# A change to a kernel

A Trainium2 kernel in raw Bass. Each change is traced through the code before it is run; then its result is given, and at the end why.

## The inputs

From the reference program:

~~~python
kernel_name = 'mk_macaron_d1_jaxref_r4_37a46c'
_drawn_inputs = setup_inputs
def setup_inputs(seed: int=0):
    np.random.seed(seed)
    _w = jnp.asarray
    def _L0_attn_setup():
        import jax, jax.numpy as jnp
        import numpy as np
        H = 16
        def _split_heads(t):
            B, N, D = t.shape
            return t.reshape(B, N, H, D // H).transpose(0, 2, 1, 3)
        key = jax.random.key(seed)
        ks = jax.random.split(key, 9)
        B, N, D = (4, 1024, 256)
        mk = lambda k, shape: jax.random.normal(k, shape, dtype=jnp.float32) * 0.02
        return {'x': jax.random.normal(ks[0], (B, N, D), dtype=jnp.float32), 'Wq': mk(ks[1], (D, D)), 'bq': mk(ks[2], (D,)), 'Wk': mk(ks[3], (D, D)), 'bk': mk(ks[4], (D,)), 'Wv': mk(ks[5], (D, D)), 'bv': mk(ks[6], (D,)), 'Wo': mk(ks[7], (D, D)), 'bo': mk(ks[8], (D,))}
    _L0_attn_in = _L0_attn_setup()
    def _L0_ffn_setup():
        import jax, jax.numpy as jnp
        import numpy as np
        E = 8
        K = 2
        CF = 1.25
        key = jax.random.key(seed)
        kx, kr, kg, ku, kd = jax.random.split(key, 5)
        D, F = (256, 1024)
        x = jax.random.normal(kx, (4, 512, D), dtype=jnp.float32)
        router_w = 0.02 * jax.random.normal(kr, (E, D), dtype=jnp.float32)
        wg = jax.random.normal(kg, (E, D, F), dtype=jnp.float32) / np.sqrt(D)
        wu = jax.random.normal(ku, (E, D, F), dtype=jnp.float32) / np.sqrt(D)
        wd = jax.random.normal(kd, (E, F, D), dtype=jnp.float32) / np.sqrt(F)
        return {'x': x, 'router_w': router_w, 'wg': wg, 'wu': wu, 'wd': wd}
    _L0_ffn_in = _L0_ffn_setup()
    _d = {'L0_attn_x': _L0_attn_in['x'], 'L0_attn_Wq': _L0_attn_in['Wq'], 'L0_attn_bq': _L0_attn_in['bq'], 'L0_attn_Wk': _L0_attn_in['Wk'], 'L0_attn_bk': _L0_attn_in['bk'], 'L0_attn_Wv': _L0_attn_in['Wv'], 'L0_attn_bv': _L0_attn_in['bv'], 'L0_attn_Wo': _L0_attn_in['Wo'], 'L0_attn_bo': _L0_attn_in['bo'], 'L0_ffn_router_w': _L0_ffn_in['router_w'], 'L0_ffn_wg': _L0_ffn_in['wg'], 'L0_ffn_wu': _L0_ffn_in['wu'], 'L0_ffn_wd': _L0_ffn_in['wd']}
    _x0 = _d['L0_attn_x']
    _d['L0_attn_x'] = jax.random.normal(jax.random.fold_in(jax.random.key(seed), 1), (4, 2048, 256), dtype=_x0.dtype)
    del _x0
    return _d
def setup_inputs(seed=0):
    import zlib
    import numpy as np
    out = dict(_drawn_inputs(seed))
    spreads = {}
    factors = {'L0_attn_Wq': 26.057,
     'L0_attn_bq': 200.0,
     'L0_attn_Wv': 8.0,
     'L0_attn_bv': 5.917,
     'L0_attn_Wo': 6.276}
    for name, (base, spread) in spreads.items():
        noise = np.random.default_rng([zlib.crc32(name.encode()), seed]).standard_normal(out[name].shape)
        drawn = base * np.exp(spread * noise) if base else spread * noise
        out[name] = jnp.asarray(drawn.astype(out[name].dtype))
    for name, factor in factors.items():
        out[name] = (out[name] * factor).astype(out[name].dtype)
    return out
~~~

## The kernel

This version passes the check below. Parts that the changes do not touch are left out, as marked.

~~~python
import concourse.bass as bass
from concourse import mybir
from contextlib import ExitStack
from collections import namedtuple
def macaron_block(nc, x, wq, bq, wv, bv, wo, bo, router_w, wg, wu, wd, out):
    f32, f16, b16, i32, u32, i16 = (mybir.dt.float32, mybir.dt.float16, mybir.dt.bfloat16,
                               mybir.dt.int32, mybir.dt.uint32, mybir.dt.int16)
    ALU, ACT, AX = mybir.AluOpType, mybir.ActivationFunctionType, mybir.AxisListType
    add, sub, mult = ALU.add, ALU.subtract, ALU.mult
    P = 128
    B, SEQ, D = x.shape
    N = B * SEQ
    E, _, F = wg.shape
    C = int(1.25 * N / E)
    NT = N // P
    KD = D // P
    FT = F // P
    H = 16
    DH = D // H
    HS = float((DH ** 0.5) ** -0.25)
    QTOP = 2.0 ** 14
    BT = SEQ // P
    QUADS = BT // 4
    ST = C // P
    CH = 4
# ... lines 26 to 31 stand in the diff
    TC = NT // G4
    LT = 8
    LP = NT // LT
    EPS = 1e-5
    XSCALE = 2.0 ** 10
    WTOP = 13
    LOOP_STEPS = 56
    HSHIFT = 2.0 ** -39
    ROUNDS = 5
    RADIX = 8
    HALF_BITS = 15
    LOWS = 1 << HALF_BITS
    CUTS = RADIX - 1
    BY_DVE = 5
    NEVER = float(1 << 20)
    ONE = 1 << 23
    ROUND = 1.5 * 2.0 ** 23
    HALF = (P - 1) / 2
    xf = x.rearrange("b n d -> (b n) d")
    of = out.rearrange("b n d -> (b n) d")
    x_v = xf.rearrange("(t p) d -> p t d", p=P)
    o_v = of.rearrange("(t p) d -> p t d", p=P)
    ctx = ExitStack()
    with ctx:
        def sb(name, shape, dt):
            return ctx.enter_context(nc.sbuf_tensor(name, shape, dt))
        def sem(name):
            return ctx.enter_context(nc.semaphore(name))
        bank = [ctx.enter_context(nc.psum_tensor(f"bank{i}", [P, 512], f32)) for i in range(8)]
        RW = D + E
        rows_d = nc.dram_tensor("rows_d", [N, RW], f32, kind="Internal").ap()
        x1_d = nc.dram_tensor("x1_d", [N, D], f32, kind="Internal").ap()
        rows_v = rows_d[:, 0:D].rearrange("(t p) c -> p t c", p=P)
        weights_v = rows_d[:, D:RW].rearrange("(c g p) w -> p g c w", p=P, g=G4)
        x1_v = x1_d.rearrange("(t p) d -> p t d", p=P)
        xs = sb("xs", [P, NT, D], f32)
        flat = xs[:, :, :].rearrange("p t d -> p (t d)")
        hcols = FT * C
        hid = flat[:, 0:hcols].bitcast(f16).rearrange("p (a f c) -> p a f c", a=2, f=FT)
        stage = flat[:, hcols:hcols + ST * D].rearrange("p (s d) -> p s d", s=ST)
# ... lines 72 to 88 left out
        slot_b = sb("slot_b", [P, ST], f32)
# ... lines 90 to 124 left out
        hot_b = sb("hot_b", [P, 2, LT, ST], b16)
        hot_v = sb("hot_v", [P, 2, LT, 2, ST], b16)
        id_next = sb("id_next", [P, ST], u32)
        id_cur = sb("id_cur", [P, ST], u32)
        w_next = sb("w_next", [P, ST], f32)
        w_tmp = sb("w_tmp", [P, ST], f32)
        w_fac = sb("w_fac", [P, ST], f32)
# ... lines 132 to 137 left out
        wdn = sb("w16_d", [P, 2, FT, D], f16)
# ... lines 139 to 142 left out
        gat_w = sb("gat", [P, ST, RW], f32)
        gat = gat_w[:, :, :].rearrange("p s c -> p (s c)").bitcast(f16).rearrange("p (s c) -> p s c", s=ST)
        xT = sb("xT", [P, 2 * KD, C], f16)
# ... lines 146 to 149 left out
        act_s = unit_buf[:, 0:2 * CW].rearrange("p (b c) -> p b c", b=2)
        h32 = unit_buf[:, 2 * CW:(2 + HB) * CW].rearrange("p (b c) -> p b c", b=HB)
# ... lines 152 to 165 left out
        qb = gat[:, :, :].rearrange("p s c -> p (s c)")[:, 0:4 * G4 * D].bitcast(f32).rearrange(
            "p (b t d) -> p b t d", b=2, t=G4)
        ekb = xT[:, :, :].rearrange("p k c -> p (k c)")[:, 0:4 * G4 * D].bitcast(f32).rearrange(
# ... lines 169 to 184 left out
        s_const = sem("constants_ready")
        s_rwld = sem("router_loaded")
        s_boot = sem("boot_steps_dve")
        s_boota = sem("boot_steps_act")
        s_bootpe = sem("boot_steps_pe")
        s_gstep = sem("pool_const_steps")
        s_bootx = sem("boot_scale_steps")
        s_passed = sem("waits_passed")
        s_atw = sem("attention_loaded")
        def ffn_sems(p):
            names = ("loaded kept stat_ready rstd_ready xn_ready hi_ready lo_ready stored0 stored1 turned turned_ok cent_ready "
                     "logit_ready logit_out dstep ex_ready w_ready wt_turned masked signed parts_ready counted cuts_ready ranked "
                     "offset_ready slots_ready back_turned hot_a_ready hot_b_ready hot_v_ready piece_used ids_ready "
                     "raw_g raw_u raw_d amax_ready amax_all scales_ready gu_hi gu_lo d_hi d_lo cur_ready "
                     "g_ready u_ready s_ready h32_ready hhi_ready h_ready d_ready d_out landed added "
                     "wfac_ready").split()
            first = E * "ab".index(p)
            scaled = "ab".index(p)
            only_first = ("loaded", "amax_ready", "amax_all")
            return namedtuple("FfnSems", names + ["first", "scaled"])(
                *(None if scaled and n in only_first else sem(f"{n}_{p}") for n in names), first, scaled)
        class Chain:
            def __init__(self, eng, sm):
                self.eng, self.sm, self.base, self.n = eng, sm, 0, 0
            def mark(self, ins):
                self.n += 1
                return ins.then_inc(self.sm, 1)
            def wait(self):
                self.eng.wait_ge(self.sm, self.base + self.n)
            def step(self, ins):
                self.mark(ins)
                self.wait()
            def enter(self, i, per):
                self.start, self.per = self.base + self.n, per
                self.base, self.n = self.start + i * per, 0
# ... lines 220 to 227 stand in the diff
        at = namedtuple("AttentionSems", at_names)(*(sem(f"at_{n}") for n in at_names))
        x1_first = sem("at_x1_first")
        xt_in = [sem(f"at_rows_turned{r}") for r in range(2)]
        qt_in = [sem(f"at_queries_turned{r}") for r in range(2)]
        block = ctx.enter_context(nc.Block())
        bank16 = [b[:, :].bitcast(f16) for b in bank]
        def settle(eng):
            eng.sem_inc(s_passed, 1)
        def scales(ch, v, a, s, inv):
            ch.step(v.tensor_scalar_max(s, a, 2.0 ** -20))
            ch.step(v.tensor_scalar(s.bitcast(i32), s.bitcast(i32), 0x7F800000, None, ALU.bitwise_and))
            ch.step(v.tensor_scalar(s.bitcast(i32), s.bitcast(i32), -1.0, float((254 + WTOP) * ONE), mult, add))
            ch.step(v.tensor_scalar(inv.bitcast(i32), s.bitcast(i32), -1.0, float(254 * ONE), mult, add))
        def raw_src(n):
            pick = (lambda w: w[n:n + 1, :, :]) if isinstance(n, int) else (lambda w: w[bass.ds(n, 1), :, :])
            return [pick(wg).rearrange("o (k p) f -> p (o k) f", p=P),
                    pick(wu).rearrange("o (k p) f -> p (o k) f", p=P),
                    pick(wd).rearrange("o (j p) d -> p (o j) d", p=P)]
        raw_dst = [raw[0].rearrange("p (k f) -> p k f", k=KD),
                   raw[1].rearrange("p (k f) -> p k f", k=KD),
                   raw[2].rearrange("p (j d) -> p j d", j=FT)]
        def halves(m, h):
            if m < 2:
                r = raw_dst[m][:, :, h * F // 2:(h + 1) * F // 2]
                w = wgu[m][:, :, :, h * F // 2:(h + 1) * F // 2]
            else:
                r = raw_dst[2][:, h * FT // 2:(h + 1) * FT // 2, :]
                w = wdn[:, :, h * FT // 2:(h + 1) * FT // 2, :]
            return r, w[:, 0], w[:, 1]
        def bc(ap, axis, n):
            ap = ap.unsqueeze(axis)
            shape = list(ap.shape)
            shape[axis] = n
            return ap.to_broadcast(shape)
        def col(ap, i, n=1):
            return ap[:, i:i + n] if isinstance(i, int) else ap[:, bass.ds(i, n)]
# ... lines 264 to 266 left out
        def tiles(ap, t, n):
            return ap[:, t:t + n] if isinstance(t, int) else ap[:, bass.ds(t, n)]
# ... lines 269 to 304 left out
        def _(pool):
# ... lines 306 to 308 left out
            for m in (ident, ident16):
                gs.mark(pool.affine_select(out=m[:, :], in_=m[:, :], compare_op=ALU.not_equal, fill=1.0, base=0,
                                           pattern=[[-1, P]], channel_multiplier=1))
            for S in sems:
                for sm, n in ((S.stored0, 16), (S.stored1, 16), (S.turned_ok, 2), (S.lo_ready, 2), (S.logit_out, 1),
                              (S.s_ready, 2), (S.h32_ready, 2), (S.h_ready, HB), (S.d_out, 2), (S.d_ready, 1),
                              (S.piece_used, 2)):
                    pool.sem_inc(sm, n)
            pool.sem_inc(at.x2, 2)
            small = dict(allow_small_or_imprecise_dtypes=True)
            gs.mark(pool.iota(edesc[:, :], [[-1, E]], base=E, channel_multiplier=0, **small))
            gs.step(pool.memset(mhalf[:, :], -0.5))
            gs.mark(pool.iota(slot_a[:, :, :], [[1, P], [0, LT]], base=0, channel_multiplier=0, **small))
            gs.mark(pool.iota(slot_b[:, :], [[P, ST]], base=P, channel_multiplier=0, **small))
            gs.mark(pool.iota(val[:, :, 0], [[1, NT]], base=1, channel_multiplier=0, **small))
            gs.mark(pool.iota(val[:, :, 1], [[0, NT]], base=0, channel_multiplier=1, **small))
            gs.mark(pool.memset(ones_sq[:, :], 1.0))
            for r in range(ROUNDS):
                gs.mark(pool.iota(cuts_at[:, r, 0:CUTS], [[RADIX ** (ROUNDS - 1 - r), CUTS]],
                                  base=RADIX ** (ROUNDS - 1 - r), channel_multiplier=0, **small))
            gs.step(pool.memset(cuts_at[:, :, CUTS:], 0.0))
            gs.mark(pool.tensor_scalar(cuts_at[:, :, BY_DVE:CUTS], cuts_at[:, :, BY_DVE:CUTS], 0.5, None, sub))
            pool.wait_ge(s_boot, 2)
            for k in range(CUTS):
                gs.mark(pool.tensor_scalar(enough[:, k, :], sel8[:, :], float(C) - (0 if k < BY_DVE else N / 2) - NEVER,
                                           NEVER, mult, add))
            for m, weight in enumerate((1.0, -0.5)):
                gs.mark(pool.tensor_scalar(sel16[:, m, :], sel8[:, :], weight, None, mult))
            gs.step(pool.affine_select(out=before_e[:, :], in_=same_e[:, :], compare_op=ALU.is_gt, fill=0.0, base=0,
                                       pattern=[[1, P]], channel_multiplier=-1))
            pool.sem_inc(s_const, 1)
            def list_piece(S, n, i):
                r, at = i % 2, slice(i * LT, (i + 1) * LT)
                pool.wait_ge(S.hot_b_ready, LP * n + i + 1)
                pool.tensor_tensor(hot_v[:, r], bc(hot_b[:, r], 2, 2), bc(val[:, at, :], 3, ST), mult).then_inc(S.hot_v_ready, 1)
# ... lines 344 to 354 stand in the diff
                        list_piece(S, e + 1, i)
                    gather(S, e + 1)
                for s in range(ST):
                    pool.wait_ge(S.d_out, ST * e + s + 1 + 2)
                    settle(pool)
                    pool.indirect_dma_start(
                        out=dst, out_offset=bass.IndirectOffsetOnAxis(ap=id_cur[:, s:s + 1], axis=0),
                        in_=stage[:, s, :], in_offset=None, bounds_check=N - 1, compute_op=add).then_inc(S.added, 16)
                pool.wait_ge(S.added, 16 * ST * e + 16 * ST)
                pool.sem_inc(S.landed, 1)
            def ffn(S, dst, head, beside):
                def power(q, r):
                    pool.wait_ge(S.stat_ready, q + 1)
                    pool.tensor_tensor(rstd[:, r, :], rstd[:, r, :], mhalf[:, :], ALU.pow).then_inc(S.rstd_ready, 1)
                def low(q, r):
                    pool.wait_ge(S.hi_ready, q + 1)
                    pool.tensor_tensor(rows[:, r, :, D:2 * D], xn[:, r, :, :], rows[:, r, :, 0:D],
                                       sub).then_inc(S.lo_ready, 1)
                def step(i, beside):
                    power(2 * i + 1, 1)
                    low(2 * i, 0)
                    beside(2 * i)
                    power(2 * i + 2, 0)
                    low(2 * i + 1, 1)
                    beside(2 * i + 1)
                power(0, 0)
                beside(-1)
                for i in range(head):
                    step(i, beside)
                with pool.Fori(head, STEPS - 1) as i:
                    step(i, nothing)
                power(2 * STEPS - 1, 1)
                low(2 * STEPS - 2, 0)
                low(2 * STEPS - 1, 1)
                for stored in (S.stored0, S.stored1):
                    pool.wait_ge(stored, 16 + 16 * STEPS + (16 * G4 if stored is S.stored0 else 0))
                gather(S, 0)
                pool.wait_ge(S.kept, 16 * (1 if S is sems[0] else B * QUADS))
# ... lines 393 to 422 left out
                        keys_low(*now)
                        queries_low(*now)
            ffn(sems[0], x1_d, 0, nothing)
            batches(pool, body)
            ffn(sems[1], of, 4, nothing)
        @block.sync
        def _(sp):
            sp.dma_start(rw8[:, :], router_w).then_inc(s_rwld, 16)
            sp.dma_start(wq32[:, :, :], wq.rearrange("(k p) d -> p k d", p=P)).then_inc(s_rwld, 16)
            sp.dma_start(bq32[:, :], bq.unsqueeze(0).to_broadcast([2, D])).then_inc(s_rwld, 16)
            def pair(ap, i):
                return col(ap, i * PAIR, PAIR)
            def store_rows(S, i):
                for b in range(2):
                    sp.wait_ge(S.lo_ready, 2 * i + b + 1 + 2)
                    sp.dma_start(col(rows_v, i * PAIR + b * G4, G4), rows32[:, b]).then_inc((S.stored0, S.stored1)[b], 16)
            def load_x(loaded, src_v, i):
                sp.dma_start(pair(xs, i), pair(src_v, i)).then_inc(loaded, 16)
            def load_quad(loaded, src_v, q):
                sp.dma_start(col(xs, q * G4, G4), col(src_v, q * G4, G4)).then_inc(loaded, 16)
            def ffn_in(S, src_v):
                load_quad(S.loaded, src_v, 0)
                sp.wait_ge(S.loaded, 16)
                load_quad(S.loaded, src_v, 1)
                sp.wait_ge(S.loaded, 32)
                load_x(S.loaded, src_v, 1)
                with sp.Fori(0, STEPS - 2) as i:
                    sp.wait_ge(S.loaded, 16 * i + 48)
                    load_x(S.loaded, src_v, i + 2)
                    store_rows(S, i)
                store_rows(S, STEPS - 2)
                store_rows(S, STEPS - 1)
                first_raw(S)
            def first_raw(S):
                for dst, src, loaded in zip(raw_dst, raw_src(0), (S.raw_g, S.raw_u, S.raw_d)):
# ... lines 458 to 481 stand in the diff
                    sp.dma_start(weights_v[:, g], wT[:, g * P:(g + 1) * P].rearrange(
                        "p (c w) -> p c w", w=E)).then_inc(S.stored0, 16)
# ... lines 484 to 490 stand in the diff
            for dst, src in ((wv32[:, :, :], wv.rearrange("(k p) d -> p k d", p=P)),
                             (wo32[:, :, :], wo.rearrange("(k p) d -> p k d", p=P)),
                             (bo_b[:, :], bo.unsqueeze(0).to_broadcast([P, D]))):
                sp.dma_start(dst, src).then_inc(s_atw, 16)
            sp.dma_start(bv_p[:, :], bv.rearrange("(k p) -> p k", p=P), allow_slow_non_contiguous=True).then_inc(s_atw, 16)
            experts(sems[0])
            def load_quads(n, q, quads):
                wait_for(sp, at.x1_in, 16 * n)
                sp.dma_start(xs[:, q * G4:(q + quads) * G4], x1_v[:, q * G4:(q + quads) * G4]).then_inc(at.x1_in, 16)
            def keep(q):
                sp.wait_ge(at.x2, 2 * q + 2 + 2)
                settle(sp)
                sp.dma_start(col(o_v, q * G4, G4), col(xs, q * G4, G4)).then_inc(sems[1].kept, 16)
            def turn_x(b, j):
                q = QUADS * b + j
                sp.wait_ge(at.lo, q + 1)
                settle(sp)
                wait_for(sp, at.q, 2 * (q - 1))
                settle(sp)
                sp.dma_start_transpose(at_xt[j % 2].rearrange("p t c n -> p (t c) n"),
                                       at_rows[j].rearrange("p t c -> p (t c)")).then_inc(xt_in[j % 2], 16)
            def turn_q(b, j):
                q = QUADS * b + j
                sp.wait_ge(at.qlo, q + 1)
                settle(sp)
                wait_for(sp, at.out, 2 * (q + 1 - QUADS))
                settle(sp)
                sp.dma_start_transpose(qT[:, G4 * j:G4 * (j + 1)].rearrange("p t c n -> p (t c) n"),
                                       qrow[:, j % 2].rearrange("p t c -> p (t c)")).then_inc(qt_in[j % 2], 16)
            def body(b, steps):
                for j in steps:
                    _, ahead, _, _, past, done = quads(b, j)
                    late = not (isinstance(b, int) and b == 0) and j < 2
                    if past and not late:
# ... lines 525 to 562 left out
        def _(act):
# ... lines 564 to 566 left out
            def ffn_in(S, head, beside):
# ... lines 568 to 571 left out
                def turned(q):
                    for k in range(2):
                        act.wait_ge(S.turned, 2 * q + k + 1)
# ... lines 575 to 580 left out
                def step(i, beside):
                    high(i, 0)
                    turned(2 * i - 1)
                    logits_out(i - 1)
                    beside(2 * i)
                    high(i, 1)
                    turned(2 * i)
                    beside(2 * i + 1)
                def exponentials(h):
                    act.wait_ge(S.cent_ready, h + 1)
                    act.activation(route_part(t1, h), route_part(lg, h), ACT.Exp).then_inc(S.ex_ready, 1)
                high(0, 0)
                beside(-1)
                high(0, 1)
                beside(0)
                turned(0)
                beside(1)
                for i in range(1, 1 + head):
                    step(i, beside)
                with act.Fori(1 + head, STEPS - 1) as i:
                    step(i, nothing)
                high(STEPS - 1, 0)
                turned(2 * STEPS - 3)
                logits_out(STEPS - 2)
                high(STEPS - 1, 1)
                exponentials(0)
                turned(2 * STEPS - 2)
                turned(2 * STEPS - 1)
                logits_out(STEPS - 1)
                exponentials(1)
                for r in range(2 * ROUNDS):
                    act.wait_ge(S.cuts_ready, r + 1)
                    for k in range(BY_DVE, CUTS):
                        act.activation(masks[:, k, :], key, ACT.Sign, scale=-1.0, bias=cand[:, k:k + 1]).then_inc(S.signed, 1)
                    act.wait_ge(S.counted, 2 * r + 1)
                    act.activation(parts[:, :], bank[4][:, 0:CUTS * E], ACT.Copy).then_inc(S.parts_ready, 1)
            def unit_silu(S, e, u):
                act.wait_ge(S.g_ready, UNITS * e + u + 1)
                act.wait_ge(S.h32_ready, UNITS * e + u + 1)
# ... lines 620 to 626 stand in the diff
                act.wait_ge(S.cur_ready, e + 1)
                for u in range(UNITS):
                    unit_silu(S, e, u)
                    if u:
                        unit_hi(S, e, u - 1)
                    if u in (1, 3):
                        if u == 1:
                            act.wait_ge(S.raw_d, 16 * e + 16)
                            act.wait_ge(S.d_ready, ST * e + 1)
                        split_hi(2, u // 2, S.d_hi)
                unit_hi(S, e, UNITS - 1)
                for s in range(ST):
                    act.wait_ge(S.d_ready, ST * e + s + 1 + 1)
                    if s == 0:
                        act.wait_ge(S.landed, e + 1)
                        act.wait_ge(S.wfac_ready, e + 1)
                    act.activation(stage[:, s, :], bank[4 + s % 2][:, 0:D], ACT.Copy,
                                   scale=w_fac[:, s:s + 1]).then_inc(S.d_out, 1)
                    k = s - SPLIT_FROM
                    if not last and 0 <= k < 4:
                        if k == 0:
                            act.wait_ge(S.scales_ready, e + 2)
                        if k < 2:
                            act.wait_ge((S.raw_g, S.raw_u)[k], 16 * e + 32)
                        split_hi(k % 2, k // 2, S.gu_hi)
            def ffn(S, head, beside):
                if S is sems[0]:
                    act.wait_ge(s_boot, 6)
                    act.activation(rwh[:, 0, :], rw8[:, :], ACT.Copy, scale=rws[0:E, 0:1]).then_inc(s_boota, 1)
                else:
                    act.wait_ge(at.gt, B * QUADS - 2)
                    act.wait_ge(at.q, 2 * B * QUADS)
                ffn_in(S, head, beside)
                act.wait_ge(S.scales_ready, 1)
                for loaded in (S.raw_g, S.raw_u):
# ... lines 662 to 664 left out
                act.wait_ge(S.kept, 16 * (1 if S is sems[0] else B * QUADS))
# ... lines 666 to 731 left out
        def _(dve):
# ... lines 733 to 790 left out
            def ffn_in(S, ch, wait_x, head, beside):
# ... lines 792 to 796 left out
                def moments(r):
                    ch.wait()
                    settle(dve)
# ... lines 800 to 951 left out
                dve.tensor_tensor_scan(wS[:, :], kT[:, :], kT[:, :], 0.0, add, ALU.max).then_inc(S.ranked, 1)
                dve.wait_ge(S.offset_ready, 2)
                ch.step(dve.tensor_scalar(tot[:, 2:3], bank[4][:, 2:3], HALF, None, add))
                dve.scalar_tensor_tensor(rT[:, :], wS[:, :], tot[:, 2:3], kT[:, :], add, mult).then_inc(S.slots_ready, 1)
                weight_scales(S, ch, 0)
                dve.wait_ge(S.back_turned, 1)
                positions(ch, 0, 1)
            def positions(ch, e, n):
                t, p = pos_i[:, :].unsqueeze(2) if n == 1 else t2[:, :, 0:n], pos_b[:, e:e + n, :].rearrange("p e t -> p t e")
                back = bank[5][:, :].rearrange("p (t e) -> p t e", e=E)[:, :, e:e + n]
                ch.step(dve.tensor_scalar(t, back, 1.0 / P, ROUND, mult, add))
                ch.step(dve.tensor_scalar(p, t, ROUND, float(P), sub, mult))
                ch.step(dve.scalar_tensor_tensor(pos_a[:, e:e + n, :].rearrange("p e t -> p t e"), back, HALF, p, add, sub))
            def list_piece(S, n, i):
                r, at = i % 2, slice(i * LT, (i + 1) * LT)
                pa, pb = (col(a[:, :, at], n)[:, 0] for a in (pos_a, pos_b))
                dve.wait_ge(S.piece_used, LP * n + i + 1)
                dve.tensor_tensor(hot_b[:, r], bc(slot_b[:, :], 1, LT), bc(pb, 2, ST),
                                  ALU.is_equal).then_inc(S.hot_b_ready, 1)
                dve.tensor_tensor(hot_a[:, r], bc(pa, 1, P), slot_a[:, :, :], ALU.is_equal).then_inc(S.hot_a_ready, 1)
                if isinstance(n, int) and n == 0:
                    dve.wait_ge(S.hot_b_ready, i + 1)
                    dve.tensor_tensor(hot_v[:, r], bc(hot_b[:, r], 2, 2), bc(val[:, at, :], 3, ST),
                                      mult).then_inc(S.hot_v_ready, 1)
            def list_read(S, ch, n):
                dve.wait_ge(S.piece_used, LP * n + LP + 2)
                ch.step(dve.tensor_scalar(w_tmp[:, :], bank[6][:, 0:ST], 1.0, float(P), ALU.max, mult))
                dve.scalar_tensor_tensor(id_next[:, :], bank[6][:, ST:2 * ST], -float(P), w_tmp[:, :], add,
                                         add).then_inc(S.ids_ready, 1)
                ch.mark(dve.tensor_scalar(w_next[:, :], bank[6][:, 0:ST], 1.0, 0.5 / (HSHIFT * XSCALE), ALU.min, mult))
            def unit(S, e, u):
                dve.wait_ge(S.u_ready, UNITS * e + u + 1)
                dve.wait_ge(S.s_ready, UNITS * e + u + 1 + 2)
                dve.wait_ge(S.h_ready, UNITS * e + u + 1)
# ... lines 986 to 992 stand in the diff
            def expert(S, ch, e, last):
                n = e + 1
                dve.wait_ge(S.scales_ready, e + 1)
                ch.mark(dve.tensor_copy(sc_cur[:, 2:3], sc_next[:, 2:3]))
                ch.mark(dve.tensor_scalar(sc_cur[:, 4:5], sc_next[:, 0:1], HSHIFT, None, mult))
                ch.mark(dve.tensor_scalar(sc_cur[:, 5:6], sc_next[:, 3:4], sc_next[:, 4:5], sc_next[:, 5:6], mult, mult))
                ch.wait()
                dve.tensor_scalar(sc_cur[:, 3:4], sc_next[:, 3:4], 1.0 / XSCALE, None, mult).then_inc(S.cur_ready, 1)
                for u in range(UNITS):
                    unit(S, e, u)
                    if u:
                        unit_lo(S, e, u - 1)
                    if u in (2, 4):
                        dve.wait_ge(S.d_hi, 2 * e + u // 2)
                        split_lo(2, u // 2 - 1, S.d_lo)
                    if u == 5:
                        dve.wait_ge(S.landed, e + 1)
                        ch.mark(dve.tensor_copy(id_cur[:, :], id_next[:, :]))
                        kept = gat_w[:, :, D + e] if isinstance(e, int) else gat_w[:, :, bass.ds(e + D, 1)][:, :, 0]
                        dve.scalar_tensor_tensor(w_fac[:, :], kept, sc_cur[:, 5:6], w_next[:, :], mult,
                                                 mult).then_inc(S.wfac_ready, 1)
                    if last:
                        continue
                    if u in AMAX_AT and not S.scaled:
                        m, i = AMAX_AT[u]
                        ch.mark(weight_amax(S, m, n, i))
                    if u in PIECE_AT:
                        list_piece(S, n, PIECE_AT[u])
                    if u == 26:
                        list_read(S, ch, n)
                unit_lo(S, e, UNITS - 1)
                if not last:
                    if not S.scaled:
                        ch.wait()
                        dve.tensor_reduce(am[:, :], am4[:, :, :], AX.X, ALU.max).then_inc(S.amax_ready, 1)
                        weight_top(S, n)
                    weight_scales(S, ch, n)
                    for k in range(4):
                        dve.wait_ge(S.gu_hi, 4 * n + k + 1)
                        split_lo(k % 2, k // 2, S.gu_lo)
            def ffn(S, wait_x, head, beside):
                ch = Chain(dve, S.dstep)
                ffn_in(S, ch, wait_x, head, beside)
                route(S, ch)
                for i in range(LP):
                    list_piece(S, 0, i)
                list_read(S, ch, 0)
                positions(ch, 1, E - 1)
                for k in range(4):
                    dve.wait_ge(S.gu_hi, k + 1)
                    split_lo(k % 2, k // 2, S.gu_lo)
                with dve.Fori(0, E - 1) as e:
                    ch.enter(e, 3 + 1 + 2 + (0 if S.scaled else 12 + 4))
# ... lines 1046 to 1057 left out
            def stats(b, j):
# ... lines 1059 to 1069 left out
                settle(dve)
# ... lines 1071 to 1075 left out
            def finish(b, j):
                q = QUADS * b + j
                for k in range(2):
                    dve.wait_ge(at.out, 2 * q + k + 1)
                    settle(dve)
# ... lines 1081 to 1130 left out
            def body(b, steps):
                for j in steps:
# ... lines 1133 to 1136 left out
                    if m is not None and j == 0:
# ... lines 1138 to 1142 left out
                    if m is not None and j == 0:
# ... lines 1144 to 1148 left out
                    if m is not None and j == 0:
# ... lines 1150 to 1152 left out
                    if m is not None and j == 0:
# ... lines 1154 to 1172 left out
            def x_loaded(i, r):
                first = isinstance(i, int) and i == 0
                dve.wait_ge(sems[0].loaded, 16 * (r + 1 if first else i + 2))
# ... lines 1176 to 1181 left out
        def _(pe):
# ... lines 1183 to 1196 left out
            def ffn_in(S, head, beside):
                def turn(q, r):
                    pe.wait_ge(S.lo_ready, q + 1 + 2)
                    for k in range(2):
# ... lines 1201 to 1206 left out
                        i.then_inc(S.turned, 1)
                def logits(q, r):
                    for k in range(2):
                        pe.wait_ge(S.turned_ok, 2 * q + k + 1 + 2)
                        for t in range(2):
                            o = (r * G4 + 2 * k + t) * E
                            for j, (a, w) in enumerate(HALVES):
# ... lines 1214 to 1252 left out
                    else:
                        pe.wait_ge(S.signed, (CUTS - BY_DVE) * r + k - BY_DVE + 1)
                    for g in range(4):
                        mm = pe.matmul(bank[4][:, k * E:(k + 1) * E], masks[:, k, g * P:(g + 1) * P],
                                       sel16[:, k // BY_DVE, :], start=(g == 0), stop=(g == 3))
                    if last:
                        mm.then_inc(S.counted, 1)
                for r in range(2 * ROUNDS):
                    order = (0, 1, 2, BY_DVE, 3, 4, BY_DVE + 1)
                    for k in order:
                        tally(r, k, k == order[-1])
                    pe.wait_ge(S.parts_ready, r + 1)
                    pe.matmul(bank[2][:, 0:CUTS * E], ones_sq[:, :], parts[:, :], start=True, stop=True).then_inc(S.counted, 1)
                if not S.scaled:
                    weight_turn(S, 0)
                pe.wait_ge(S.ranked, 1)
                pe.matmul(bank[4][:, 0:1], same_e[:, :], cnt[:, 0:1], start=True, stop=True)
                pe.matmul(bank[4][:, 1:2], before_e[:, :], cnt[:, 1:2], start=True, stop=True).then_inc(S.offset_ready, 1)
                if not S.scaled:
                    weight_spread(S, 0)
                pe.wait_ge(S.ranked, 2)
                pe.matmul(bank[4][:, 2:3], before_e[:, :], wS[:, 4 * P - 1:4 * P], start=True,
                          stop=True).then_inc(S.offset_ready, 1)
                pe.wait_ge(S.slots_ready, 1)
                for g in range(G4):
                    last = pe.transpose(back[:, g], rT[:, g * P:(g + 1) * P], ident[:, :])
                last.then_inc(S.back_turned, 1)
            def list_piece(S, n, i):
                pe.wait_ge(S.hot_a_ready, LP * n + i + 1)
                pe.wait_ge(S.hot_v_ready, LP * n + i + 1)
                for t in range(LT):
                    last = pe.matmul(bank[6][:, 0:2 * ST], hot_a[:, i % 2, :, t],
                                     hot_v[:, i % 2, t].rearrange("p v s -> p (v s)"),
                                     start=(i == 0 and t == 0), stop=(i == LP - 1 and t == LT - 1))
                last.then_inc(S.piece_used, 1)
# ... lines 1288 to 1298 stand in the diff
                        for j, (a, w) in enumerate(HALVES):
                            for k in range(KD):
                                mm = pe.matmul(bank[2 * m + u % 2][:, 0:CW], wgu[m][:, w, k, f * P:(f + 1) * P],
                                               xT[:, a * KD + k, c * CW:(c + 1) * CW],
                                               start=(j == 0 and k == 0), stop=(j == 2 and k == KD - 1))
                        mm.then_inc(done, 1)
                    if not last and u in PE_PIECE_AT:
# ... lines 1306 to 1313 stand in the diff
                            mm = pe.matmul(bank[4 + s % 2][:, 0:D], hid[:, a, f, s * P:(s + 1) * P], wdn[:, w, f, :],
                                           start=(f == 0 and j == 0), stop=(f == FT - 1 and j == 2))
                    mm.then_inc(S.d_ready, 1)
                    if not last and not S.scaled and s == AMAX_TURN:
                        weight_turn(S, n)
                    if not last and not S.scaled and s == AMAX_SPREAD:
                        weight_spread(S, n)
            def ffn(S, head, beside):
                ffn_in(S, head, beside)
                route(S)
                for i in range(LP):
                    list_piece(S, 0, i)
                with pe.Fori(0, E - 1) as e:
                    expert(S, e, False)
                expert(S, E - 1, True)
            def attention_start():
                for k in range(KD):
                    if k == 0:
                        pe.wait_ge(at.dstep, KD)
                    i = pe.matmul(bank[7][:, k * D:(k + 1) * D], mbv[:, k, :], wo32[:, k, :], start=True, stop=True)
                i.then_inc(at.a, 1)
            def queries(b, j, k):
                q = QUADS * b + j
                wait_for(pe, at.cent, q)
                if k == 0:
                    pe.wait_ge(xt_in[j % 2], turned_by((b, j)))
                for t in range(2):
                    for n, (a, w) in enumerate(HALVES):
                        for d in range(KD):
                            i = pe.matmul(bank[2 + k][:, t * D:(t + 1) * D], at_xt[j % 2][:, 2 * k + t, a * KD + d, :],
                                          wq16[:, w, d, :], start=(n == 0 and d == 0), stop=False)
                    i = pe.matmul(bank[2 + k][:, t * D:(t + 1) * D], bq_one[:, :], bq16[:, :], start=False, stop=True)
                i.then_inc(at.q, 1)
            def keys(b, j):
                pe.wait_ge(at.eklo, QUADS * b + j + 1)
                for t in range(G4):
                    for m in range(KD):
                        for n, (a, w) in enumerate(HALVES):
# ... lines 1352 to 1359 left out
            def finish(b, j):
# ... lines 1361 to 1364 left out
                for k in range(2):
                    if j:
                        pe.wait_ge(at.x2, 2 * q + k - 1 + 2)
                    for t in range(2):
                        for n, (a, w) in enumerate(HALVES):
# ... lines 1370 to 1394 left out
            def body(b, steps):
                for j in steps:
                    _, _, turned, _, past, done = quads(b, j)
# ... lines 1398 to 1401 left out
                    if turned:
                        queries(*turned, 0)
                    if j == 0 and in_batches(b - 1):
                        m2_turn(b - 1)
                    if turned:
                        queries(*turned, 1)
# ... lines 1408 to 1453 left out
~~~

## The check

Each version is built for the chip and then run in the instruction-level simulator with its race detector on. The run must end, and the outputs must be finite and agree with the reference within bounds. A version can fail by a data race, a semaphore race, a deadlock, NaN or inf, wrong values, a read of memory that it has not written, or a refusal by the build. The simulator fills memory that was never written with NaN and refuses most reads of bytes that still belong to an earlier tile. The race detector takes semaphore waits and drains, with what follows from them, as order. Queue order serves between TensorE's matmuls and transposes, except in the row-tile case below; on another engine it does not order a compute instruction's write after an earlier compute instruction's read, whatever the distance. It also counts as data races, when nothing orders them, two engines on one PSUM bank and 32-partition quadrant, reads included; two matmuls from different row tiles of one tiling mode into one bank and quadrant; and two Pool instructions in which different Q7 cores both read or both write the same 16 partitions, the cores being counted from each operand's start partition. A wait on an engine's compute instruction covers its earlier compute instructions. Most reads of SBUF or PSUM bytes last written under another tensor's name are refused, padding included.

## Change 1, to the kernel above

~~~diff
--- before.py
+++ after.py
@@ -26,6 +26,9 @@
     CW = C // CH
     HB = 4
     UNITS = FT * CH
+    PARTS = ((0,), (1, 2), (3, 4), (5, 6, 7), (8, 9))
+    NEEDED_BY = [s * P // CW for s in range(ST)]
+    READ_TILL = [((s + 1) * P - 1) // CW for s in range(ST)]
     G4 = 4
     PAIR = 2 * G4
     STEPS = NT // PAIR
@@ -220,8 +223,8 @@
             def leave(self, trips):
                 assert self.n == self.per, (self.n, self.per)
                 self.base, self.n = self.start + trips * self.per, 0
-        gathered = [sem(f"gathered{j}") for j in range(ST // 2)]
-        turned = [sem(f"rows_turned{j}") for j in range(ST // 2)]
+        gathered = [sem(f"gathered{j}") for j in range(len(PARTS))]
+        turned = [sem(f"rows_turned{c}") for c in range(CH)]
         sems = [ffn_sems("a"), ffn_sems("b")]
         at_names = ("x1_in stat rstd xn hi lo q cent ex qs qhi qlo ekhi eklo gt gt_out "
                     "out x2 ctx ctm a m_amax m_max m_scale m_hi m_lo dstep").split()
@@ -344,11 +347,12 @@
             def gather(S, n):
                 pool.wait_ge(S.ids_ready, n + 1)
                 settle(pool)
-                for s in range(ST):
-                    pool.indirect_dma_start(
-                        out=gat_w[:, s, :], out_offset=None, in_=rows_d,
-                        in_offset=bass.IndirectOffsetOnAxis(ap=id_next[:, s:s + 1], axis=0),
-                        bounds_check=N - 1).then_inc(gathered[s // 2], 16)
+                for j, blocks in enumerate(PARTS):
+                    for s in blocks:
+                        pool.indirect_dma_start(
+                            out=gat_w[:, s, :], out_offset=None, in_=rows_d,
+                            in_offset=bass.IndirectOffsetOnAxis(ap=id_next[:, s:s + 1], axis=0),
+                            bounds_check=N - 1).then_inc(gathered[j], 16)
             def expert(S, e, dst, last):
                 if not last:
                     for i in range(LP):
@@ -458,24 +462,24 @@
                     sp.dma_start(dst, src).then_inc(loaded, 16)
             def load_raw(S, n):
                 src = raw_src(n)
-                sp.wait_ge(gathered[ST // 2 - 1], 32 * (n + S.first))
+                sp.wait_ge(gathered[-1], 16 * len(PARTS[-1]) * (n + S.first))
                 settle(sp)
                 for m, (loaded, split) in enumerate(((S.raw_g, S.gu_lo), (S.raw_u, S.gu_lo), (S.raw_d, S.d_lo))):
                     sp.wait_ge(split, n * (4 if m < 2 else 2))
                     sp.dma_start(raw_dst[m], src[m]).then_inc(loaded, 16)
             def turn_rows(S, n, units=None):
-                for s in range(ST):
-                    if units is not None and s % 2 == 0:
-                        chunk = ((s + 2) * P - 1) // CW
-                        sp.wait_ge(S.u_ready, units - CH + chunk + 1)
-                        settle(sp)
-                    if s % 2 == 0:
-                        sp.wait_ge(gathered[s // 2], 32 * (n + S.first) + 32)
-                        settle(sp)
-                    if units is not None and s and s % 2 == 0:
-                        sp.wait_ge(turned[s // 2 - 1], 32 * (n + S.first) + 32)
-                        settle(sp)
-                    sp.dma_start_transpose(xT[:, :, s * P:(s + 1) * P], gat[:, s, 0:2 * D]).then_inc(turned[s // 2], 16)
+                for j, blocks in enumerate(PARTS):
+                    sp.wait_ge(gathered[j], 16 * len(blocks) * (n + S.first + 1))
+                    settle(sp)
+                    for s in blocks:
+                        c = NEEDED_BY[s]
+                        if units is not None and (s == 0 or READ_TILL[s] > READ_TILL[s - 1]):
+                            sp.wait_ge(S.u_ready, units + FT * (READ_TILL[s] + 1))
+                            settle(sp)
+                        if units is not None and s and NEEDED_BY[s - 1] < c:
+                            sp.wait_ge(turned[c - 1], 16 * NEEDED_BY.count(c - 1) * (n + S.first + 1))
+                            settle(sp)
+                        sp.dma_start_transpose(xT[:, :, s * P:(s + 1) * P], gat[:, s, 0:2 * D]).then_inc(turned[c], 16)
             def experts(S):
                 sp.wait_ge(S.w_ready, 2)
                 for g in range(G4):
@@ -484,7 +488,7 @@
                 turn_rows(S, 0)
                 with sp.Fori(0, E - 1) as e:
                     load_raw(S, e + 1)
-                    turn_rows(S, e + 1, UNITS * e + UNITS)
+                    turn_rows(S, e + 1, UNITS * e)
                 sp.wait_ge(S.landed, E + 1)
             ffn_in(sems[0], x_v)
             sp.dma_start(x1_v, xs[:, :, :]).then_inc(sems[0].kept, 16)
@@ -620,7 +624,7 @@
                 act.activation(act_s[:, u % 2, :], bank[u % 2][:, 0:CW], ACT.Silu,
                                scale=sc_cur[:, 3:4]).then_inc(S.s_ready, 1)
             def unit_hi(S, e, u):
-                f, c = divmod(u, CH)
+                c, f = divmod(u, FT)
                 act.wait_ge(S.h32_ready, UNITS * e + u + 1 + 2)
                 act.activation(hid[:, 0, f, c * CW:(c + 1) * CW], h32[:, u % HB, :], ACT.Copy).then_inc(S.hhi_ready, 1)
             def expert(S, e, last):
@@ -986,7 +990,7 @@
                 dve.scalar_tensor_tensor(h32[:, u % HB, :], bank[2 + u % 2][:, 0:CW], sc_cur[:, 4:5], act_s[:, u % 2, :],
                                          mult, mult).then_inc(S.h32_ready, 1)
             def unit_lo(S, e, u):
-                f, c = divmod(u, CH)
+                c, f = divmod(u, FT)
                 dve.wait_ge(S.hhi_ready, UNITS * e + u + 1)
                 dve.tensor_tensor(hid[:, 1, f, c * CW:(c + 1) * CW], h32[:, u % HB, :],
                                   hid[:, 0, f, c * CW:(c + 1) * CW], sub).then_inc(S.h_ready, 1)
@@ -1288,11 +1292,10 @@
             def expert(S, e, last):
                 n = e + 1
                 for u in range(UNITS):
-                    f, c = divmod(u, CH)
-                    if u < CH:
-                        for j in range(-(-u * CW // (2 * P)), -(-(u + 1) * CW // (2 * P))):
-                            pe.wait_ge(turned[j], 32 * (e + S.first) + 32)
-                    if u in (0, UNITS // 2):
+                    c, f = divmod(u, FT)
+                    if f == 0:
+                        pe.wait_ge(turned[c], 16 * NEEDED_BY.count(c) * (e + S.first + 1))
+                    if u in (0, FT // 2):
                         pe.wait_ge(S.gu_lo, 4 * e + (2 if u == 0 else 4))
                     for m, (free, done) in enumerate(((S.s_ready, S.g_ready), (S.h32_ready, S.u_ready))):
                         pe.wait_ge(free, UNITS * e + u + 1)
@@ -1306,8 +1309,7 @@
                         list_piece(S, n, PE_PIECE_AT[u])
                 pe.wait_ge(S.d_lo, 2 * e + 2)
                 for s in range(ST):
-                    chunk = ((s + 1) * P - 1) // CW
-                    pe.wait_ge(S.h_ready, UNITS * e + UNITS - CH + chunk + 1 + HB)
+                    pe.wait_ge(S.h_ready, UNITS * e + FT * (READ_TILL[s] + 1) + HB)
                     pe.wait_ge(S.d_out, ST * e + s + 1)
                     for f in range(FT):
                         for j, (a, w) in enumerate(HALVES):
~~~

### Trace

1. The hunks in order, with C=1280, CW=320, ST=10, FT=8, UNITS=32.
 - Constants: PARTS, NEEDED_BY = 0,0,0,1,1,2,2,2,3,3 and READ_TILL = 0,0,1,1,1,2,2,3,3,3.
 - Semaphores: `gathered` is one per part (5), `turned` one per chunk (4).
 - Pool `gather`: the same ten indirect DMAs into `gat_w`, incrementing `gathered[j]`.
 - SP `load_raw` and `turn_rows`: waits rewritten with PARTS (the value in `load_raw` stays the same), `turned[c]`, and `units` now UNITS*e.
 - SP loop: the argument of `turn_rows`.
 - ACT `unit_hi` and DVE `unit_lo`: `c, f = divmod(u, FT)`, which indexes `hid`.
 - PE `expert`: chunk-outer order, one `turned[c]` wait per chunk, `gu_lo` at u=0 and 4, new `h_ready` values.

2. Do PARTS and the counts agree? The parts hold 1, 2, 2, 3 and 2 blocks, covering 0..9 once. One round gives `gathered` 16, 32, 32, 48, 32, and SP waits `16 * len(blocks) * (n + S.first + 1)`: 16 and 32 at n=0, 80 and 160 at n=4, 256 for part 1 at n=7 of the second pass. `load_raw` waits 32*(n+first) on part 4, rounds 0..n-1. `turned` receives 48, 32, 48, 32 a round, and PE waits `16 * NEEDED_BY.count(c) * (...)`. The counts agree.

3. Does PE have the rows each chunk reads? Chunk 0 (columns 0-319) needs blocks 0-2, all on `turned[0]`. Chunk 1 (320-639) needs 2, 3, 4; block 2 was waited for earlier. Chunk 2 (640-959) needs 5-7. Chunk 3 (960-1279) needs 7-9; 7 came with `turned[2]`. Closed by the waits at u=0, 8, 16 and 24.

4. Can a transpose for e+1 overwrite `xT` still in use? Block 0 waits `u_ready` 32e+8, the end of chunk 0. Block 2 waits 32e+16, block 5 waits 32e+24, block 7 waits 32e+32. Blocks 1, 3, 4, 6, 8 and 9 share the last limit. `mm.then_inc(done, 1)` for m=1 covers the earlier matmuls. The same waits put a new round's `turned[c]` increments after PE's wait on the old round. No conflict.

5. Weights and `hid`: at u=4, f=4 starts the second half of F, and PE waits `gu_lo` 4e+4 there. In the down projection, s=0 waits `h_ready` 32e+8+4, s=2 waits 32e+20, s=9 waits 32e+36. With the preset of HB=4 these mean 8, 16 and 32 finished units. ACT, DVE and PE use the same (c, f) mapping. Consistent.

6. Is the next gather into `gat_w` after the transposes that read it? Pool waits `ids_ready` n+1, which DVE gives in `list_read` at u==26, after `unit(S, e, 26)` waited `u_ready` 32e+27. PE reached that unit after the `turned[3]` wait at u=24, and after `turned[0..2]`. All ten transposes of round e have ended. This order holds.

7. `gat_w` has another reader. DVE at u==5 has `kept = gat_w[:, :, D + e]` and then `dve.scalar_tensor_tensor(w_fac[:, :], kept, ...)`. The middle slice takes all ten blocks, so the read covers column D+e of blocks 0 to 9. The writer is `out=gat_w[:, s, :]`, whole rows of RW=D+E columns. What orders gathers 3..9 of round e before this read?

8. Before the change, DVE's wait on `u_ready` for unit 5 followed PE's waits on all five `turned` semaphores in units 0 to 3. SP had issued those transposes after waiting for every `gathered`. That chain covered ten blocks.

9. After the change, `unit(S, e, 5)` waits `u_ready` 32e+6. Up to u=5 PE has waited only `turned[0]`, for blocks 0, 1, 2. SP issued those after `gathered[0]` and `gathered[1]`. Its waits on `gathered[2]`, `[3]` and `[4]` come later in SP's program and precede only `turned[1..3]`. PE first waits for those at u=8, 16 and 24. So the chain orders blocks 0-2 alone; blocks 3-9 need some other wait.

10. Could `dve.wait_ge(S.landed, e + 1)` supply it? For e≥1 the increment comes from Pool after `pool.wait_ge(S.added, ...)`, which counts scatters. Round e's gathers were issued earlier on Pool, but issue is not completion: the Trainium skill's DMA page says DMAs through the same engine or queue are not ordered, and only the full completion semaphore shows landed data. `added` is not `gathered`. For e=0 the line giving the first `landed` is left out, so the argument does not need to rest on it.

11. Other waits before u==5. `raw_d` at 16e+16 on ACT, behind `d_hi`, is for expert e: `load_raw(S, e)` precedes `turn_rows(S, e, ...)` and waits rounds up to e-1 only. `gu_hi` for expert e rests on the same earlier load. `s_ready`, `h_ready`, `hhi_ready` and `piece_used` come from compute on data already covered. `weight_amax` might wait for the next raw load, which does follow round e's gathers; AMAX_AT is left out, but `not S.scaled` removes it throughout the second pass, and `if last: continue` at the last expert. In the second pass at e=1 nothing printed reaches `gathered[2..4]` of that round.

12. So in the second pass, e=1, DVE reads `gat_w[:, 3:10, D+1]` with no wait on `gathered[2..4]` of that round between the DMAs of `gather(S, 1)` into those bytes and the read. The missing wait does not depend on how long the gathers take; had they not landed, `w_fac` would carry the previous expert's weight column.

13. Deadlock? PE at u=24 needs `turned[3]`, given by `turn_rows(e)`, which SP issues before `load_raw(e+1)`. In `turn_rows(e+1)` SP waits `gathered[0]`, which needs DVE's u==26, and that needs only round e. No cycle appears, so the run gets far enough to meet the race.

14. Weighing: the transposes, `xT`, `hid`, weights and counts hold. One fault remains: the routing-weight read at u==5 relied on PE having waited for all blocks by unit 3, and PE now waits per chunk. The forecast is a data race on `gat_w` between Pool's gather DMAs and DVE's read for `w_fac`. The missing wait is certain in the second pass, and in the first it is also unordered unless a left-out line orders it.

Verdict before the run: it fails with a data race (chance of passing: 5 in 100).

### Result

The version failed with a data race.

~~~text
RaceCondition: Single-core race (core 0)
READ(gat) without proper synchronization with prior op WRITE(gat) that updates gathered2 to 16, but this READ only waited on gathered2 >= 0. The prior op is SDMA packets on SWDGE queue 0 (qPoolDynamic) engines 0,1,2,3,4,5,6,7,8,9,10,11,12,13,14,15 (#3 on engine 0).
Prior Instruction I-159 :  PL DMACopy out=[dt.float32@gat_set+792:[[2640, 128], [1, 264]]] in=[dt.float32@rows_d_set:[[264, 8192], [1, 264]], dt.uint32@id_next_set+3:[[10, 128], [1, 1]], R[Pool_val_8191_157]] queue=qPoolDynamic mode=Copy oob_is_err=True cce_op=AluOpType.bypass single_packet=False ant_dge_precooked=False  update:S[gathered2]+=16
Current Instruction I-3929 : DVE TensorScalarPtr out=[dt.float32@w_fac_set:[[10, 128], [1, 10]]] in=[dt.float32@gat_set:R[DVE_tmp_3934][[2640, 128], [264, 10]], dt.float32@sc_cur_set+5:[[6, 128], [1, 1]], dt.float32@w_next_set:[[10, 128], [1, 10]]] op0=AluOpType.mult reverse0=False op1=AluOpType.mult reverse1=False apply_transpose=False is_tensor_scalar_addr=False is_scalar_tensor_tensor=True is_tensor_tensor_scan=False negate_second_output=False  update:S[wfac_ready_a]++1
~~~

## Trying a fix

Step 9 found this: offset 792 is 3*264, block 3 of part 2, whose `gathered2` the DVE read for `wfac_ready_a` never inherits. The read needs an order behind all five parts; unit 24 follows PE's `turned[3]` wait, so the read moves there without stalling unit 5.

~~~diff
--- before.py
+++ after.py
@@ -1013,4 +1013,5 @@
                         dve.wait_ge(S.landed, e + 1)
                         ch.mark(dve.tensor_copy(id_cur[:, :], id_next[:, :]))
+                    if u == UNITS - FT:
                         kept = gat_w[:, :, D + e] if isinstance(e, int) else gat_w[:, :, bass.ds(e + D, 1)][:, :, 0]
                         dve.scalar_tensor_tensor(w_fac[:, :], kept, sc_cur[:, 5:6], w_next[:, :], mult,
~~~

At u==24 DVE has waited `u_ready` 32e+25, behind PE's `turned[3]` wait and so behind every `gathered` wait on SP. The read still precedes `list_read` at u==26, whose `ch.step` covers it before `w_next` changes and before Pool gathers again. ACT needs `wfac_ready` only after its units, and chain counts stay equal. The remaining risk is a fault that the race hid, in the new transpose order or a left-out line; it looks small. Chance of passing: 88 in 100.

The patched version passed the check.

The run confirms that the read of `gat_w` at u==24 is ordered behind the gathers and that `w_fac` is still ready in time; the patched version was not run on a chip. The patch cures the fault and adds no wait. The chunk order stays whole, while `wfac_ready` now comes 19 units later. DVE waits for the full counts of all five `gathered` semaphores at u==5 would be another mend.

## Why change 1 failed

The rule comes from the check: a read needs an order, from waits or drains and what follows from them, that covers the write, here the completion of every gather of the round. Before change 1, PE waited for all five `turned` semaphores in units 0 to 3, so DVE's wait for unit 5 covered all ten blocks.

A chip has the same gap: the Trainium skill's DMA page says that only the full completion count shows that data has landed. Whether stale bytes would appear in practice is not run.

The trace in hindsight. The forecast was right, by the right cause; steps 7 to 9 decided it. Step 2 is false in "256 for part 1 at n=7 of the second pass": 16 × 2 × 16 = 512; 256 belongs to part 0. Step 12 is false in "`w_fac` would carry the previous expert's weight column": stale blocks hold the previous round's rows, but the read still takes column D+e, so the current expert's weight of other tokens. Steps 10 and 11 left the first `landed` and AMAX_AT open and fell back on the second pass, e=1. The message is of round 0 of the first pass, so no left-out line orders the read there. The run does not test what steps 10 to 12 say of e=1: the same DMA page also says that a semaphore increment lands only after every earlier write from its SDMA engine, so the full count of `added` may cover the earlier gathers there.

To carry over. When one wait for a whole buffer is split into waits per chunk, list every other reader of that buffer, such as a side column read by another engine, and check that its chain still reaches the last chunk's completion.
